# A change to a kernel

A Trainium2 kernel in raw Bass. Each change is traced through the code before it is run; then its result is given, and at the end why.

## The inputs

From the reference program:

~~~python
kernel_name = 'mk_vit_tower_cls_d1_tok_img4096_r4_efc593'
~~~

The reference program's inputs, by name, type and shape:

~~~text
x: float32 [64, 128, 64, 2]
cls_tok: float32 [1, 1, 1024]
L0_tok_log_dt: float32 [128]
L0_tok_B: float32 [128, 64, 2]
L0_tok_inv_A_real: float32 [128, 64]
L0_tok_A_imag: float32 [128, 64]
L0_attn_w_down: float32 [128, 1024]
L0_attn_b_down: float32 [128]
L0_attn_w_up: float32 [1024, 128]
L0_attn_b_up: float32 [1024]
L0_attn_gate1: float32 []
L0_attn_hy_in_w: float32 [552, 128]
L0_attn_hy_conv_w: float32 [288, 1, 7]
L0_attn_hy_conv_b: float32 [288]
L0_attn_hy_dt_bias: float32 [4]
L0_attn_hy_A_log: float32 [4]
L0_attn_hy_D: float32 [4]
L0_attn_hy_fcD_w: float32 [4, 256]
L0_attn_hy_norm_w: float32 [256]
L0_attn_hy_out_w: float32 [128, 256]
L0_ffn_base_W: float32 [1024, 1024]
L0_ffn_base_b: float32 [1024]
L0_ffn_router_W: float32 [15, 1024]
L0_ffn_router_b: float32 [15]
L0_ffn_A: float32 [8, 16, 1024]
L0_ffn_B: float32 [8, 1024, 16]
L0_ffn_expert_map: int32 [15]
~~~

## The kernel

This version passes the check below. Parts that the changes do not touch are left out, as marked.

~~~python
from contextlib import ExitStack
import numpy as np
import concourse.bass as bass
from concourse import mybir
F32 = mybir.dt.float32
F32R = mybir.dt.float32r
I32 = mybir.dt.int32
ALU = mybir.AluOpType
ACT = mybir.ActivationFunctionType
AX = mybir.AxisListType
P = 128
PI = float(np.pi)
# ... lines 13 to 17 left out
class Step:
    def __init__(self, sem, per, unit=1):
        self.sem, self.per, self.unit = sem, per, unit
    def after(self, eng, n, j=None):
# ... lines 22 to 24 left out
        eng.wait_ge(self.sem, (n * self.per + j) * self.unit)
def build(nc, x, cls_tok, log_dt, tok_B, inv_A_real, A_imag, w_down, b_down, w_up, b_up, gate1, in_w,
          conv_w, conv_b, dt_bias, A_log, hy_D, fcD_w, norm_w, out_w, base_W, base_b, router_W, router_b,
          lora_A, lora_B, expert_map, out, pairs=64):
    CS, NHT, NST, _ = x.shape
    DM, HID = w_down.shape
    KC = HID // P
    DIN = out_w.shape[1]
    NH = A_log.shape[0]
    HD = DIN // NH
    DST = (conv_w.shape[0] - DIN) // 2
    TAPS = conv_w.shape[2]
    NE, RK, _ = lora_A.shape
    NR = router_W.shape[0]
    FW = HID + P + NR + 1
    HALF = HID // 2
# ... lines 41 to 47 stand in the diff
        def sb(name, shape, dt=F32, ctx=None):
            return (ctx or keep).enter_context(nc.sbuf_tensor(name, shape, dt))
        def sem(name):
            return keep.enter_context(nc.semaphore(name))
# ... lines 52 to 55 left out
        Dbc = lone[:, 10:14]
# ... lines 57 to 79 left out
        wu_hi = sb("wu_hi", [P, HID], F32R)
        wu_lo = sb("wu_lo", [P, HID], F32R)
        lb_hi = sb("lb_hi", [P, HID], F32R)
        lb_lo = sb("lb_lo", [P, HID], F32R)
# ... lines 84 to 99 stand in the diff
        cb = sb("cb", [P, 2])
        cwb = sb("cwb", [P, TAPS])
        TP, TJR, TSR = slice(0, 16), slice(16, 32), slice(32, 35)
# ... lines 103 to 105 left out
        T = sb("T", [P, 2, HID])
        HB = sb("HB", [P, 2, HID])
# ... lines 108 to 112 left out
        TB = sb("TB", [P, 2, 2, NTAB])
        with ExitStack() as early:
# ... lines 115 to 121 stand in the diff
        fall = sb("fall", [P, HCH, NL])
        omt, sig, alp, bet = (sb(n, [P, NHT]) for n in ("omt", "sig", "alp", "bet"))
        lst = sb("lst", [P, NL])
# ... lines 125 to 130 stand in the diff
        banks += [bXYZ[:, 512 * k:512 * (k + 1)] for k in range(3)]
        stage += [HB[:, k, :] for k in range(2)]
        NS = len(stage)
        pieces = [("d", 0), ("b", 0)] + [("w", o) for o in range(4)] + [("u", 0)] + [("w", o) for o in range(4, KC)] + \
                 [("A", 0), ("r", 0)]
        s_ld = [sem(f"s_ld{i}") for i in range(NS)]
# ... lines 137 to 140 left out
        def weight_job(n, g):
            kind, o = pieces[n]
            rows = NR if kind == "r" else P
            ks = slice(4 * g, 4 * g + 4)
            src = [stage[n % NS][0:rows, (4 * g + k) * P:(4 * g + k + 1) * P] for k in range(4)]
# ... lines 146 to 150 left out
            hi, lo = (wu_hi, wu_lo) if kind == "u" else (lb_hi, lb_lo)
            hi, lo = (w[:, 512 * g:512 * g + 512].rearrange("p (a b) -> p a b", a=4) for w in (hi, lo))
# ... lines 153 to 194 left out
        def products(pool, c):
# ... lines 196 to 198 left out
            ib, ia, rb = frac[:, :, 0:16], frac[:, :, 16:32], fall[:, :, 0:16]
# ... lines 200 to 203 left out
            TT(rb, Vr, be, ALU.mult).then_inc(s_tab, 1)
# ... lines 205 to 208 left out
            TT(Vi, rb, ia, ALU.subtract).then_inc(s_tab, 1)
# ... lines 210 to 213 left out
        with ExitStack() as tmp:
            def ts(name, shape, dt=F32):
                return sb(name, shape, dt, tmp)
# ... lines 217 to 219 left out
            fc_s = ts("fc_s", [NH, DIN])
            ow_s = ts("ow_s", [P, DIN])
            nw = ts("nw", [P, 2])
            alog = ts("alog", [P, NH])
            gate = ts("gate", [P, 1])
            gt0 = ts("gt0", [P, 1])
# ... lines 226 to 232 stand in the diff
            ai_s = ts("ai_s", [P, NST])
            ar_s = ts("ar_s", [P, NST])
            b_s = ts("b_s", [P, NST, 2])
# ... lines 236 to 245 left out
            def tsem(name):
                return tmp.enter_context(nc.semaphore(name))
            s_small = tsem("s_small")
# ... lines 249 to 255 stand in the diff
            jobs = [([inw_s[:, 2, :], inw_s[:, 3, :]], P, wx[:, :].rearrange("p (a b) -> p a b", a=2), None, 1.0, -1),
# ... lines 257 to 270 stand in the diff
            def _(sp):
                def small(dst, src):
                    sp.dma_start(dst, src).then_inc(s_small, 16)
                sp.dma_start(ldt[:, :], log_dt.unsqueeze(0).broadcast_to([P, NHT])).then_inc(s_first, 16)
# ... lines 275 to 285 left out
                small(nw[:, 0:1], norm_w[0:P].unsqueeze(1))
                small(nw[:, 1:2], norm_w[P:DIN].unsqueeze(1))
                cwr = conv_w.rearrange("c a k -> c (a k)")
# ... lines 289 to 296 stand in the diff
                small(alog[:, :], A_log.unsqueeze(0).broadcast_to([P, NH]))
                small(Dbc[:, :], hy_D.unsqueeze(0).broadcast_to([P, NH]))
                small(bdn[:, :], b_down.unsqueeze(1))
                small(gate[:, :], gate1.broadcast_to([P, 1]))
                sp.wait_ge(s_zero, 3)
                for k in range(2):
                    small(bc_s[32 * k:32 * k + DST, :], in_w[2 * DIN + DST * k:2 * DIN + DST * (k + 1), :])
                    for r0 in (32 * k, 64 + 32 * k):
                        small(cwb[r0:r0 + DST, :], cwr[DIN + DST * k:DIN + DST * (k + 1), :])
                        small(cbb[r0:r0 + DST, :], conv_b[DIN + DST * k:DIN + DST * (k + 1)].unsqueeze(1))
                n = pieces.index(("b", 0))
# ... lines 308 to 313 stand in the diff
                keep_tables(sp, 0)
            @block.gpsimd
            def _(pool):
# ... lines 317 to 336 left out
                pool.iota(lst_i[:, 0:16], pattern=[[1, 16]], base=0, channel_multiplier=0).then_inc(s_consts, 1)
                pool.iota(lst_i[:, 16:32], pattern=[[16, 16]], base=0, channel_multiplier=0).then_inc(s_consts, 1)
# ... lines 339 to 350 stand in the diff
                pool.memset(U[:, :, :, :], 0.0)
# ... lines 352 to 359 left out
                pool.wait_ge(s_small, 16 * NSMALL)
# ... lines 361 to 384 left out
            def _(act):
# ... lines 386 to 402 left out
                falls(act, 0)
# ... lines 404 to 410 stand in the diff
                    act.activation(dst, cols, ACT.Copy, scale=scale).then_inc(s_first_hi, 1)
            @block.vector
            def _(dve):
# ... lines 414 to 431 left out
                for k, src in enumerate((ai_s[:, :], ar_s[:, :], b_s[:, :, 0], b_s[:, :, 1])):
                    dve.tensor_copy(dup[:, k, :, :], src.unsqueeze(2).broadcast_to([P, NST, 2])).then_inc(s_dup, 1)
# ... lines 434 to 511 left out
                put("al", STT(V["al"], V["t1"], odcm2[:, 0:1], V["al"], ALU.mult, ALU.add))
                after("be0")
# ... lines 514 to 522 stand in the diff
                link(dve.reciprocal(al1[:, :], gate[:, :]))
                link(TS(be1[:, :], al1[:, :], -1.0, 1.0, ALU.mult, ALU.add))
# ... lines 525 to 527 left out
        carried = nc.dram_tensor("carried", (TILES, P, HID + P), F32, kind="Internal").ap()
# ... lines 529 to 537 left out
        CX = sb("CX", [P, 2, 4, CS])
        CB = sb("CB", [P, 2, CS])
        XS = sb("XS", [P, 2 * 4 * CS])
        BT = sb("BT", [DST, 4 * CS])
        CT = sb("CT", [DST, 4 * CS])
# ... lines 543 to 549 left out
        GTS = sb("GTS", [P, 2, P], F32R)
# ... lines 551 to 555 left out
        XD = sb("XD", [P, 2 * NH, HD])
        GT = sb("GT", [P, P])
        SP16 = {n: sb("sp_" + n, [P, 2, 2, NH]) for n in ("x", "a", "u", "z", "w", "p", "dt", "aa")}
        DD = sb("DD", [P, 2 * NH])
# ... lines 560 to 567 left out
        bO = banks[0:3]
        bR = banks[2]
        SPLIT = (0, C1, C2, HID)
        RH, RL = HC, HC + P
        HT = slice(HC + FW - HID, HC + FW - HID + P)
# ... lines 573 to 589 stand in the diff
            c, unit = c if isinstance(c, tuple) else (c, 1)
            S[n] = Step(sem(n), c, unit)
        stored = [sem("stored_even"), sem("stored_odd")]
        carry = [sem("carry_even"), sem("carry_odd")]
# ... lines 594 to 601 left out
        def inc(ins, name):
            ins.then_inc(S[name].sem, S[name].unit)
        def wait(eng, n, **at):
            for name, j in at.items():
                S[name].after(eng, n, j)
        def apart(eng):
            eng.nop(nofuse=True)
        def active(i, lag, count):
            return (not isinstance(i, int)) or 0 <= i - lag < count
        def v3(ap, b):
            return ap.rearrange("p (a b) -> p a b", b=b)
# ... lines 613 to 619 stand in the diff
        RING2 = (bO[0], bR)
        assert JOBS == JOBS_FROM[-1]
# ... lines 622 to 636 left out
        with nc.Block() as block:
            @block.sync
            def _(sp):
                def body(i, p):
# ... lines 641 to 644 left out
                    if isinstance(i, int) and i == CLS:
                        wait(sp, i - 2, xh1=1)
                        wait_carry(sp, i - 2, p)
                        sp.dma_start(T[:, p, :], cls_tok[0].broadcast_to([P, HID])).then_inc(S["cls_in"].sem, 16)
                    if active(i, 5, TILES):
                        store(i - 5, 1 - p)
                    if active(i, 3, TILES):
                        src = at(carried, i - 3)
                        wait_carry(sp, i - 3, 1 - p)
                        wait(sp, i - 4, tr2=2)
# ... lines 655 to 658 left out
                        inc(sp.dma_start(XM[:, :], src[:, HID:HID + P]), "fetched")
                    if active(i, 0, TILES):
                        dst = at(carried, i)
# ... lines 662 to 668 stand in the diff
                        keep_tables(sp, chunk_at(i))
                    if isinstance(i, int) and i == CHUNKS - 2:
# ... lines 671 to 678 left out
                def load_x(t, p):
                    wait(sp, t - 2, xt=1, xswap=1, v1=1, wr=1, v2=1, wi=2)
                    apart(sp)
                    if isinstance(t, int) and t <= CHUNKS:
                        sp.wait_ge(s_kept, 16 * (2 * t // HCH + 1))
                    tb = tables[t] if isinstance(t, int) else tables[bass.ds(t, 1)].rearrange("a f b k -> (a f) b k")
                    sp.dma_start(TB[:, p, :, :], tb).then_inc(x_in[p], 16)
                    for b in range(2):
                        h = t * 2 + b
                        src = x[:, h, :, :].rearrange("c n r -> c (n r)") if isinstance(t, int) \
                            else x[:, bass.ds(h, 1), :, :].rearrange("c a n r -> c (a n r)")
                        sp.dma_start(XI[CS * b:CS * (b + 1), p, :], src).then_inc(x_in[p], 16)
                def store(t, p):
                    wait(sp, t, fin=4)
                    apart(sp)
                    if isinstance(t, int) and t == CLS:
                        sp.dma_start(out[:, 0, :], HB[0:CS, p, :]).then_inc(stored[p], 16)
                        return
                    for b in range(2):
                        row = t * 2 + b + 1
                        dst = out[:, row, :] if isinstance(t, int) else out[:, bass.ds(row, 1), :].rearrange("c a d -> c (a d)")
                        sp.dma_start(dst, HB[CS * b:CS * (b + 1), p, :]).then_inc(stored[p], 16)
                iterations(sp, body)
                sp.wait_ge(stored[0], 16 * (CLS + 1))
                sp.wait_ge(stored[1], 16 * CLS)
# ... lines 704 to 712 stand in the diff
                    def swap():
                        if A:
# ... lines 715 to 731 left out
                    def shift_none():
                        if A:
                            wait(pool, i, xtc=1)
                            wait(pool, i - 1, km=2)
                            apart(pool)
                            inc(pool.tensor_copy(W[:, :, 0, :], XTC[:, 0, :, :]), "wi")
                    def gram_back():
                        if G:
                            wait(pool, r, g4=2)
                            wait(pool, r - 1, ns=1)
                            dtB = SP16["dt"][:, 1, :, :].unsqueeze(3).broadcast_to([P, 2, NH, CS])
                            inc(pool.tensor_tensor(NB[:, :, :].rearrange("p (a h) t -> p a h t", a=2),
# ... lines 744 to 750 stand in the diff
                    def root_y():
                        if G:
# ... lines 753 to 755 left out
                    def root_1():
                        if A1:
                            wait(pool, i, st1=4)
                            wait(pool, i - 1, xh1=1, sd1=1)
                            inc(pool.tensor_tensor(RS1[:, :], VE1[:, :], half_neg[:, 0:1], ALU.pow), "rs1")
                    def deviation_1():
                        if A1:
                            wait(pool, i, rs1=1)
                            wait(pool, i - 1, tt=1)
                            apart(pool)
                            inc(pool.tensor_scalar(SD1[:, :], RS1[:, :], 1.0, 1.0, ALU.mult, ALU.add), "sd1")
                    def carry_h():
                        if A1:
# ... lines 769 to 774 stand in the diff
                            wait(pool, td - 1, xh2=1)
                            inc(pool.tensor_tensor(RS2[:, :], VE2[:, :], half_neg[:, 0:1], ALU.pow), "rs2")
                    def decays_back(part):
                        if H:
                            wait(pool, q, asp=2)
                            wait(pool, r, seg=1)
                            inc(pool.tensor_tensor(RB[:, part, :, :], m_gt[:, :].unsqueeze(1).broadcast_to([P, 2 * NH, CS]),
                                                   decays(1, part), ALU.mult), "rb")
                    def add_bc(s):
                        if H:
                            wait(pool, q, cbm=s)
# ... lines 786 to 791 stand in the diff
                    shift_imag()
                    shift_none()
# ... lines 794 to 801 left out
                    root_2()
                    decays_back(0)
# ... lines 804 to 809 stand in the diff
            @block.scalar
            def _(act):
                def copy(dst, src, name, scale=1.0):
                    inc(act.activation(dst, src, ACT.Copy, scale=scale), name)
                def body(i, p):
                    A, A1 = active(i, 0, CLS), active(i, 0, TILES)
                    D, E = active(i, 4, TILES), active(i, 5, TILES)
                    H, G = active(i, 1, TILES + 2), active(i, 2, TILES + 2)
                    q, r, td, te = i - 1, i - 2, i - 4, i - 5
# ... lines 819 to 827 left out
                    def weight_hi(j):
                        job = job_at(i, j)
                        if job:
                            k, src, m, hi, lo = job
# ... lines 832 to 834 left out
                    def conv_first(c):
                        if H:
                            wait(act, q, pin=1 if c < 2 else 3)
                            wait(act, q - 1, trx=1, gram=1)
                            if c < 2:
                                src = bX[:, :].rearrange("p (c g t) -> p c g t", c=2, g=4)[:, c]
                                inc(act.activation(CX[:, c], src, ACT.Identity, bias=cb[:, c:c + 1],
                                                   scale=cw[:, c, TAPS - 1:TAPS]), "conv0")
                            else:
                                src = bY[:, 0:2 * CS].rearrange("p (g t) -> p g t", g=2)
# ... lines 845 to 865 left out
                    def norm_1():
                        if A1:
                            wait(act, i, nm1=1, rs1=1)
                            wait(act, i - 1, tr1=2)
                            inc(act.activation(H0[:, :], T[:, p, :], ACT.Identity, bias=NM1[:, 0:1], scale=RS1[:, 0:1]), "xh1")
                    def norm_2():
                        if D:
                            wait(act, td, nm2=1, rs2=1, h1=2)
                            inc(act.activation(T2[:, :], HB[:, p, :], ACT.Identity, bias=NM2[:, 0:1], scale=RS2[:, 0:1]), "xh2")
                    def gated_hi():
                        if D:
                            wait(act, td, gt=1)
                            wait(act, td - 1, up=2)
                            copy(GTS[:, 0, :], GT[:, :], "gth")
                    def keep_x():
                        if A:
                            wait(act, i, xt=1)
                            wait(act, i - 1, wr=1, wi=2)
                            copy(XTC[:, :, :, :].rearrange("p a b c -> p (a b c)"), bK[:, 0:256], "xtc")
                    def keep_xs():
# ... lines 886 to 892 stand in the diff
                            inc(act.activation(EX[:, :, :].rearrange("p a b -> p (a b)"), bZ[:, :], ACT.Exp), "ex")
                    def keep_h(b, h):
                        if A:
                            wait(act, i, km=b + 1)
                            wait(act, i - 2, xh1=1)
                            wait_carry(act, i - 2, p)
                            copy(T[CS * b:CS * (b + 1), p, HALF * h:HALF * (h + 1)], bK[CS * h:CS * (h + 1), :], "hev")
                    def exp_router():
                        if E:
                            wait(act, te, sm=2)
                            wait(act, te - 1, sm=NSM)
                            inc(act.activation(EL[:, :], LG[:, :], ACT.Exp, bias=NM[:, 0:1], accum_out=SE[:, 0:1]), "se")
                    def squares(a):
                        if G:
                            wait(act, r, yz=1)
                            wait(act, r - 1, ms=1)
                            if a:
                                wait(act, r, sq=1)
                            inc(act.activation(SQ[:, :], v3(XD[:, :, :].rearrange("p a b -> p (a b)"), 256)[:, a, :],
                                               ACT.Square, accum_out=SSQ[:, a:a + 1]), "sq")
                    def keep_y():
                        if G:
                            wait(act, r, tyn=1, mm=1)
# ... lines 916 to 953 left out
                    def gelu():
# ... lines 955 to 1009 left out
            def _(dve):
                TT, TS, STT = dve.tensor_tensor, dve.tensor_scalar, dve.scalar_tensor_tensor
                def body(i, p):
                    A, A1 = active(i, 0, CLS), active(i, 0, TILES)
                    D, E = active(i, 4, TILES), active(i, 5, TILES)
                    H, G = active(i, 1, TILES + 2), active(i, 2, TILES + 2)
                    q, r, td, te = i - 1, i - 2, i - 4, i - 5
                    xd = XD[:, :, :].rearrange("p a b -> p (a b)")
# ... lines 1018 to 1024 left out
                    def weight_lo(j):
                        job = job_at(i, j)
                        if job:
                            k, src, m, hi, lo = job
# ... lines 1029 to 1031 left out
                    def conv(s, c):
                        if H:
# ... lines 1034 to 1037 left out
                            src = bX[:, :].rearrange("p (c g t) -> p c g t", c=2, g=4)[:, c]
# ... lines 1039 to 1077 left out
                    def kernel_p():
                        if A:
                            wait_x(dve, i, p)
                            wait(dve, i - 1, km=2)
# ... lines 1082 to 1087 left out
                    def shift_real():
                        if A:
                            wait(dve, i, xtc=1)
                            wait(dve, i - 1, km=2)
                            inc(TT(W[:, :, 1:4, :], XTC[:, 0, :, :].unsqueeze(2).broadcast_to([P, 2, 3, CS]),
                                   TB[:, p, :, TSR].unsqueeze(3).broadcast_to([P, 2, 3, CS]), ALU.mult), "wr")
                    def shift_sum():
                        if A:
                            wait(dve, i, wi=1, wr=1)
# ... lines 1097 to 1105 stand in the diff
                            else:
                                ins = TT(GB[:, :, 0:CS - 1], gr[:, :, 1:CS],
                                         m_gt[:, 0:CS - 1].unsqueeze(1).broadcast_to([P, 2, CS - 1]), ALU.mult)
# ... lines 1109 to 1119 stand in the diff
                            wait(dve, r - 1, outp=1, mm=1)
                            dtF = SP16["dt"][:, 0, :, :].unsqueeze(3).broadcast_to([P, 2, NH, CS])
                            inc(TT(NF[:, :, :].rearrange("p (a h) t -> p a h t", a=2),
                                   GF[:, :, :].unsqueeze(2).broadcast_to([P, 2, NH, CS]), dtF, ALU.mult), "nf")
                    def gram_sum():
                        if G:
                            wait(dve, r, nf=1, nb=1)
                            inc(TT(NF[:, :, :], NF[:, :, :], NB[:, :, :], ALU.add), "ns")
                    def mix_matrix():
                        if G:
                            wait(dve, r, ns=1, ex=1)
                            wait(dve, r - 1, yy=1)
                            inc(TT(Mt[:, :, :], NF[:, :, :], EX[:, :, :], ALU.mult), "mm")
                    def add_skip():
                        if G:
                            wait(dve, r, yy=1, xd=1)
                            inc(TT(xd, bX[:, :], xd, ALU.add), "y1")
                    def times_z():
                        if G:
                            wait(dve, r, y1=1, sz=1)
# ... lines 1140 to 1241 left out
                    def shift_2():
                        if D:
                            wait(dve, td, rs2=1)
                            wait(dve, td - 1, xh2=1)
                            inc(STT(NM2[:, :], MV2[:, 0:1], -1.0, RS2[:, 0:1], ALU.mult, ALU.mult), "nm2")
                    def split_lo(g):
                        if D:
                            wait(dve, td, xhi=g + 1)
                            wait(dve, td - 2, o=3)
                            ks = slice(4 * g, 4 * g + 4)
                            inc(TT(XLO[:, p, ks, :], v3(bT[:, :], P), XHI[:, p, ks, :].bitcast(F32), ALU.subtract), "xlo")
                    def decays_forth(part):
                        if H:
                            wait(dve, q, asp=part + 1)
                            wait(dve, r, seg=1)
                            inc(TT(RF[:, part, :, :], m_lt[:, :].unsqueeze(1).broadcast_to([P, 2 * NH, CS]),
                                   decays(0, part), ALU.mult), "rf")
                    def split_decays(part):
                        if H:
                            if part == 0:
                                wait(dve, q, dtc=NDT)
                                wait(dve, r, rb=2, rf=2)
                                inc(dve.tensor_copy(AS[:, 0], SP16["aa"][:, :, :, :]), "asp")
                            else:
                                wait(dve, q, asp=1)
# ... lines 1267 to 1280 stand in the diff
                    weight_lo(2)
# ... lines 1282 to 1363 left out
            def _(pe):
                mm, tr = pe.matmul, pe.transpose
                def body(i, p):
                    A, A1 = active(i, 0, CLS), active(i, 0, TILES)
                    D, E = active(i, 4, TILES), active(i, 5, TILES)
                    H, G = active(i, 1, TILES + 2), active(i, 2, TILES + 2)
                    q, r, td, te = i - 1, i - 2, i - 4, i - 5
                    u = U[:, 1 - p, :, :].rearrange("p a t -> p (a t)")
# ... lines 1372 to 1378 stand in the diff
                            k, src, m, hi, lo = job
# ... lines 1380 to 1389 left out
                    def ffn(c0, c1, bank, ks):
# ... lines 1391 to 1397 stand in the diff
                            if a == 0:
# ... lines 1399 to 1406 stand in the diff
                        if E:
# ... lines 1408 to 1414 stand in the diff
                            wait(pe, te, hw=1, fin=1)
                            inc(tr(bR[:, HT], HW[:, :], ident[:, :]), "trh")
                    def lora(h):
                        if E:
                            wait(pe, te, hwl=1)
# ... lines 1420 to 1424 left out
                    def up(h):
                        if D:
                            if h == 0:
                                bT_free(UP)
                            else:
                                if A:
                                    wait(pe, i, hev=4)
# ... lines 1432 to 1440 stand in the diff
                        if D:
                            if g == 0:
                                wait(pe, td, xh2=1)
                                bT_free(TURN_D)
                            else:
                                wait(pe, td, xlo=1)
# ... lines 1447 to 1449 left out
                    def turn_a(g):
                        if A1:
                            if g == 0:
                                wait(pe, i, xh1=1)
                                bT_free(TURN_A)
                            else:
                                wait(pe, i, xte=1)
# ... lines 1457 to 1459 left out
                    def bT_free(user):
                        if user == TURN_D:
                            wait(pe, min(i, CLS) if isinstance(i, int) else i, xte=2)
# ... lines 1463 to 1480 left out
                    def down():
# ... lines 1482 to 1497 left out
                    def project_x():
                        if H:
                            u_ready()
                            wait(pe, r, y1=1)
# ... lines 1502 to 1504 left out
                    def project_bc():
                        if H:
                            wait(pe, min(q, TILES - 1) if isinstance(i, int) else q, gelu=1)
                            wait(pe, r, u2=1)
                            wait(pe, td, gt=1)
# ... lines 1510 to 1512 left out
                    def project_z():
                        if H:
                            wait(pe, min(q, TILES - 1) if isinstance(i, int) else q, gelu=1)
                            wait(pe, r, yte=1, u2=1)
                            wait(pe, td, gt=1)
# ... lines 1518 to 1520 left out
                    def u_ready():
                        wait(pe, min(q, TILES - 1) if isinstance(i, int) else q, gelu=1)
# ... lines 1523 to 1541 stand in the diff
                        if G:
                            wait(pe, r, rf=2, rb=2, sz=1)
# ... lines 1544 to 1546 left out
                                             dec[:, n % 2, NH * a:NH * (a + 1), :].rearrange("p h t -> p (h t)"),
                                             start=(n == 0), stop=(n == 3))
# ... lines 1549 to 1555 stand in the diff
                                    rows = slice(CS * b, CS * (b + 1))
                                    ins = mm(bX[rows, HD * k:HD * (k + 1)], Mt[rows, k, :], XS[rows, HD * k:HD * (k + 1)],
                                             start=True, stop=True)
                            inc(ins, "yy")
                    def turn_y():
                        if G:
                            wait(pe, r, yn=2, ex=1)
                            for c in range(2):
                                for a in range(2):
                                    ins = tr(bZ[:, (2 * c + a) * P:(2 * c + a + 1) * P],
                                             XD[:, NH * a + 2 * c:NH * a + 2 * c + 2, :].rearrange("p a b -> p (a b)"),
                                             ident[:, :])
# ... lines 1568 to 1574 stand in the diff
                            inc(ins, "outp")
                    weights_made()
# ... lines 1577 to 1649 left out
def kernel(**inputs):
# ... lines 1651 to 1660 left out
    steps, rows, states, _ = inputs["x"].shape
# ... lines 1662 to 1666 left out
~~~

## The check

Each version is built for the chip and then run in the instruction-level simulator with its race detector on. The run must end, and the outputs must be finite and agree with the reference within bounds. A version can fail by a data race, a semaphore race, a deadlock, NaN or inf, wrong values, a read of memory that it has not written, or a refusal by the build. The simulator fills memory that was never written with NaN and refuses most reads of bytes that still belong to an earlier tile.

## Change 1, to the kernel above

~~~diff
--- before.py
+++ after.py
@@ -41,7 +41,6 @@
     C1, C2 = 392, 784
     HC = HID - C2
     BCP = 64
-    UP_ROWS, BASE_ROWS = slice(0, 64), slice(64, P)
     TILES = pairs + 1
     CLS = pairs
     with ExitStack() as keep:
@@ -84,16 +83,15 @@
         wx = sb("wx", [P, DIN])
         wbc = sb("wbc", [P, BCP])
         wz = sb("wz", [P, DIN + 2 * NH])
+        fcT = sb("fcT", [P, 2, NH])
         owT = sb("owT", [P, 2, DM])
-        idfc = sb("idfc", [P, P + 2 * NH])
-        ident = idfc[:, NH:NH + P]
+        ident = sb("ident", [P, P])
         earlier = sb("earlier", [P, P], F32R)
         later = sb("later", [P, P], F32R)
         m_lt = sb("m_lt", [P, CS])
         m_gt = sb("m_gt", [P, CS])
-        up_sel = sb("up_sel", [P, P], F32R)
-        base_sel = sb("base_sel", [P, P], F32R)
-        biases = sb("biases", [P, HID], F32R)
+        up_rows = sb("up_rows", [P, HID])
+        base_rows = sb("base_rows", [P, HID])
         rbias = sb("rbias", [P, NR])
         onehot = sb("onehot", [P, NE, NR])
         cw = sb("cw", [P, 2, TAPS])
@@ -115,7 +113,7 @@
             stage = [sb(f"stage{k}", [P, HID], F32, early)[:, :] for k in range(4)]
         XHI = sb("XHI", [P, 2, KC, P], F32R)
         XLO = sb("XLO", [P, 2, KC, P], F32R)
-        HCH = 16
+        HCH = 8
         CHUNKS = NHT // HCH
         tab = sb("tab", [P, HCH, NTAB])
         frac = sb("frac", [P, HCH, NL])
@@ -125,6 +123,7 @@
         lsp = sb("lsp", [P, NL])
         x_in = [sem("x_in_even"), sem("x_in_odd")]
         s_kept, s_near, s_turn, s_sin, s_exp, s_vals, s_tab = (sem(n) for n in ("s_kept", "s_near", "s_turn", "s_sin", "s_exp", "s_vals", "s_tab"))
+        s_rows = sem("s_rows")
         s_wt, s_hi, s_lo = sem("s_wt"), sem("s_hi"), sem("s_lo")
         banks = [keep.enter_context(nc.psum_tensor(f"bank{i}", [P, 512], F32)) for i in range(5)]
         bXYZ = keep.enter_context(nc.psum_tensor("bXYZ", [P, 1536], F32))
@@ -226,7 +225,6 @@
             emap = ts("emap", [P, NR], I32)
             emf = ts("emf", [P, NR])
             ones = ts("ones", [P, P])
-            bias_s = ts("bias_s", [P, HID])
             earlier0 = ts("earlier0", [P, P])
             later0 = ts("later0", [P, P])
             evm = ts("evm", [P, NST])
@@ -249,7 +247,6 @@
             s_first, s_tables, s_onehot = tsem("s_first"), tsem("s_tables"), tsem("s_onehot")
             s_pool, s_dve, s_act = tsem("s_pool"), tsem("s_dve"), tsem("s_act")
             s_zero, s_masks, s_consts = tsem("s_zero"), tsem("s_masks"), tsem("s_consts")
-            s_bias, s_sel = tsem("s_bias"), tsem("s_sel")
             s_dup, s_par, s_tdt, s_exps = tsem("s_dup"), tsem("s_par"), tsem("s_tdt"), tsem("s_exps")
             s_sg, s_om, s_trig = tsem("s_sg"), tsem("s_om"), tsem("s_trig")
             s_albe, s_chain, s_first_wt, s_first_hi = tsem("s_albe"), tsem("s_chain"), tsem("s_first_wt"), tsem("s_first_hi")
@@ -257,14 +254,13 @@
                     ([inw_s[:, 0, :], inw_s[:, 1, :]], P, wz[:, 0:DIN].rearrange("p (a b) -> p a b", a=2), None, 1.0, -1),
                     ([bc_s[0:BCP, :]], BCP, wbc[:, 0:BCP].unsqueeze(1), None, 1.0, -1),
                     ([dt_s[:, :]], 2 * NH, wz[:, DIN:DIN + 2 * NH].unsqueeze(1), None, 1.0, -1),
-                    ([fc_s[:, 0:P]], NH, idfc[:, 0:NH].unsqueeze(1), None, 1.0, -1),
-                    ([fc_s[:, P:DIN]], NH, idfc[:, NH + P:P + 2 * NH].unsqueeze(1), None, 1.0, -1),
+                    ([fc_s[:, 0:P], fc_s[:, P:DIN]], NH, fcT[:, :, :], None, 1.0, -1),
                     ([ow_s[:, 0:P]], P, owT[:, 0:1, :], None, nw[:, 0:1], -1),
                     ([ow_s[:, P:DIN]], P, owT[:, 1:2, :], None, nw[:, 1:2], -1)]
             for g in range(2):
                 src, m, dst, _ = weight_job(0, g)
                 jobs.append((src, m, dst, None, 1.0, 0))
-            RING, SMALL_JOBS = 4, 8
+            RING, SMALL_JOBS = 4, 7
             NSMALL = 29
             block = tmp.enter_context(nc.Block())
             @block.sync
@@ -289,8 +285,6 @@
                 for c in range(2):
                     small(cw[:, c, :], cwr[c * P:(c + 1) * P, :])
                     small(cb[:, c:c + 1], conv_b[c * P:(c + 1) * P].unsqueeze(1))
-                small(bias_s[UP_ROWS, :], b_up.unsqueeze(0).broadcast_to([64, HID]))
-                small(bias_s[BASE_ROWS, :], base_b.unsqueeze(0).broadcast_to([64, HID]))
                 small(rbias[:, :], router_b.unsqueeze(0).broadcast_to([P, NR]))
                 small(emap[:, :], expert_map.unsqueeze(0).broadcast_to([P, NR]))
                 small(dtb[:, :], dt_bias.unsqueeze(0).broadcast_to([P, NH]))
@@ -308,6 +302,8 @@
                 st4 = stage[n].rearrange("p (a e r) -> p a e r", a=KC, e=NE)
                 for e in range(NE):
                     sp.dma_start(st4[:, :, e, :], lora_B[e].rearrange("(a p) r -> p a r", p=P)).then_inc(s_ld[n], 16)
+                for rows, src in ((up_rows, b_up), (base_rows, base_b)):
+                    sp.dma_start(rows[:, :], src.unsqueeze(0).broadcast_to([P, HID])).then_inc(s_rows, 16)
                 sp.wait_ge(s_tab, 6)
                 for t in range(2):
                     sp.dma_start(TB[:, t, :, :], tab[:, 2 * t:2 * t + 2, :]).then_inc(x_in[t], 16)
@@ -339,12 +335,6 @@
                 for k, s in enumerate((512, 256, 768)):
                     pool.iota(lst_i[:, 32 + k:33 + k], pattern=[[1, 1]], base=s,
                               channel_multiplier=0).then_inc(s_consts, 1)
-                for sel in (up_sel, base_sel):
-                    pool.memset(sel[:, :].bitcast(F32), 0.0).then_inc(s_sel, 1)
-                pool.wait_ge(s_sel, 2)
-                for k, (sel, row) in enumerate(((up_sel, 0), (up_sel, 32), (base_sel, 64), (base_sel, 96))):
-                    pool.memset(sel[row:row + 1, :].bitcast(F32), 1.0).then_inc(s_sel, 1)
-                    pool.wait_ge(s_sel, 3 + k)
                 pool.memset(half_neg[:, :], -0.5)
                 pool.memset(GF[:, :, :], 0.0)
                 pool.memset(GB[:, :, :], 0.0)
@@ -404,7 +394,6 @@
                 act.wait_ge(s_small, 16 * NSMALL)
                 act.activation(alog[:, :], alog[:, :], ACT.Exp).then_inc(s_exps, 1)
                 act.activation(gt0[:, :], gate[:, :], ACT.Exp, scale=-1.0).then_inc(s_exps, 1)
-                act.activation(biases[:, :], bias_s[:, :], ACT.Copy).then_inc(s_bias, 1)
                 for k, (src, m, dst, lo, scale, n) in enumerate(jobs):
                     act.wait_ge(s_first_wt, k + 1)
                     cols = banks[k % RING][:, 0:len(src) * m].rearrange("p (a b) -> p a b", b=m)
@@ -514,9 +503,6 @@
                 STT(V["be"], V["t1"], evc2m[:, 0:1], V["be"], ALU.mult, ALU.add).then_inc(s_albe, 1)
                 after("al")
                 values(dve, 0)
-                dve.wait_ge(s_bias, 1)
-                for lo in (slice(32, 64), slice(96, P)):
-                    TT(biases[lo, :], bias_s[lo, :], biases[lo, :].bitcast(F32), ALU.subtract)
                 dve.wait_ge(s_exps, 3)
                 link(TS(negA[:, :], alog[:, :], -1.0, None, ALU.mult))
                 link(TS(gate[:, :], gt0[:, :], 1.0, None, ALU.add))
@@ -573,17 +559,16 @@
         bK = banks[3]
         bT = banks[4]
         bX, bY, bZ = banks[5], banks[6], banks[7]
-        G0, QW = 264, P + NH
-        xf = bXYZ[:, 512 - 2 * QW:512 + 2 * QW].rearrange("p (a k) -> p a k", a=2)
+        FC0 = 2 * CS
         ZW, Z0 = DIN + 2 * NH, 512 - CS * 4 - 2 * NH
         zd = bXYZ[:, 512 + Z0:512 + Z0 + 2 * ZW].rearrange("p (a k) -> p a k", k=ZW)
         NCONV, NDT, NSM = 2 * (TAPS - 1), 13, 8
         per = dict(cls_in=(1, 16), xswap=1, xt=1, xtc=1, wr=1, wi=2, wsum=1, v1=1, v2=1, vsum=1,
-                   km=2, hev=4, st1=4, rs1=1, sd1=1, nm1=1, xh1=1, tt=1, tr1=2, xte=2, down=1, gelu=1,
+                   km=2, hev=4, st1=4, rs1=1, sd1=1, nm1=1, xh1=1, tt=2, tr1=2, xte=2, down=1, gelu=1,
                    pin=3, xms=1, conv0=4, conv=NCONV, cbm=TAPS - 1, cbc=TAPS - 1, dtc=NDT, asp=2, edt=1, xs=5, sz=1, trx=1, gram=1, xse=1,
-                   rf=2, rb=2, seg=1, ex=1, g4=2, dd=2, nf=1, nb=1, ns=1, mm=1, xd=1, yy=1, y1=1, yz=1, sq=2,
+                   rf=2, rb=2, seg=1, ex=1, g4=2, dd=1, nf=1, nb=1, ns=1, mm=1, xd=1, yy=1, y1=1, yz=1, sq=2,
                    ms=1, rs=1, yn=2, tyn=1, yte=1, outp=1, u2=1, gt=1, gth=1, gtl=1,
-                   fetched=(2, 16), up=2, h1=2, st2=4, rs2=1, nm2=1, xh2=1, tr2=2, xhi=2, xlo=2,
+                   fetched=(2, 16), up=2, h1=2, st2=4, rs2=1, nm2=1, xh2=1, hb=1, tr2=2, xhi=2, xlo=2,
                    rt=1, sm=NSM, se=1, hw=1, trh=1, hwe=1, hwl=1, o=3, fin=4)
         S = {}
         for n, c in per.items():
@@ -613,7 +598,7 @@
         def decays(d, part):
             return AS[:, part, d, :, :].bitcast(F32).rearrange("p a h -> p (a h)").unsqueeze(2) \
                 .broadcast_to([P, 2 * NH, CS])
-        LOOP_FROM, LOOP_TO, LAST = 8, CLS - 2, TILES + 5
+        LOOP_FROM, LOOP_TO, LAST = 16, CLS - 2, TILES + 5
         assert CLS % 2 == 0 and LOOP_TO > LOOP_FROM
         JOBS, JOBS_FROM = 2 * (len(pieces) - 1), (0, 4, 10, 17, 24)
         JOBS_END, LOADS = len(JOBS_FROM) - 1, ((6, 9), (9, 12), (12, 13))
@@ -662,7 +647,7 @@
                         wait(sp, i, gelu=1)
                         apart(sp)
                         sp.dma_start(dst[:, HID:HID + P], U[:, p, 0, :]).then_inc(carry[p], 16)
-                        wait(sp, i, tt=1)
+                        wait(sp, i, tt=2)
                         apart(sp)
                         sp.dma_start(dst[:, 0:HID], T[:, p, :]).then_inc(carry[p], 16)
                     if chunk_at(i):
@@ -704,9 +689,9 @@
             @block.gpsimd
             def _(pool):
                 def body(i, p):
-                    A, A1, D = active(i, 0, CLS), active(i, 0, TILES), active(i, 4, TILES)
+                    A, A1, D, E = active(i, 0, CLS), active(i, 0, TILES), active(i, 4, TILES), active(i, 5, TILES)
                     H, G = active(i, 1, TILES + 2), active(i, 2, TILES + 2)
-                    q, r, td = i - 1, i - 2, i - 4
+                    q, r, td, te = i - 1, i - 2, i - 4, i - 5
                     def table_products():
                         if chunk_at(i):
                             products(pool, chunk_at(i))
@@ -744,7 +729,7 @@
                                                    GB[:, :, :].unsqueeze(2).broadcast_to([P, 2, NH, CS]), dtB, ALU.mult), "nb")
                     def skip():
                         if G:
-                            wait(pool, r, xse=1, dd=2)
+                            wait(pool, r, xse=1, dd=1)
                             wait(pool, r - 1, yn=2, tyn=1)
                             inc(pool.tensor_tensor(XD[:, :, :], v3(XS[:, :], HD),
                                                    DD[:, :].unsqueeze(2).broadcast_to([P, 2 * NH, HD]), ALU.mult), "xd")
@@ -769,6 +754,16 @@
                             wait(pool, i, sd1=1, nm1=1, xh1=1)
                             apart(pool)
                             inc(pool.tensor_scalar(T[:, p, :], T[:, p, :], SD1[:, 0:1], NM1[:, 0:1], ALU.mult, ALU.add), "tt")
+                    def carry_bias():
+                        if A1:
+                            wait(pool, i, tt=1)
+                            if isinstance(i, int) and i == 0:
+                                pool.wait_ge(s_rows, 32)
+                            inc(pool.tensor_tensor(T[:, p, :], T[:, p, :], up_rows[:, :], ALU.add), "tt")
+                    def base_bias():
+                        if E:
+                            wait(pool, te, xh2=1)
+                            inc(pool.tensor_tensor(HB[:, 1 - p, :], HB[:, 1 - p, :], base_rows[:, :], ALU.add), "hb")
                     def root_2():
                         if D:
                             wait(pool, td, st2=4)
@@ -786,6 +781,7 @@
                             if s > 1:
                                 wait(pool, q, cbc=s - 1)
                             inc(pool.tensor_tensor(CB[:, :, s:CS], CB[:, :, s:CS], CM[:, s % 3, :, 0:CS - s], ALU.add), "cbc")
+                    base_bias()
                     swap()
                     kernel_q()
                     gram_back()
@@ -804,6 +800,7 @@
                     add_bc(6)
                     deviation_1()
                     carry_h()
+                    carry_bias()
                     decays_back(1)
                     table_products()
                 iterations(pool, body)
@@ -886,7 +883,7 @@
                         if G:
                             wait(act, r, trx=1)
                             wait(act, r - 1, xd=1)
-                            copy(v3(XS[:, :], DIN), xf[:, :, NH:NH + DIN], "xse")
+                            copy(XS[:, :], bX[:, :], "xse")
                     def exp_decays():
                         if G:
                             wait(act, r, seg=1)
@@ -1097,9 +1094,9 @@
                             inc(TT(W[:, :, 1:4, :], W[:, :, 1:4, :], WI[:, :, :, :], ALU.add), "wsum")
                     def gram(d):
                         if G:
-                            wait(dve, r, gram=1, xse=1)
+                            wait(dve, r, gram=1)
                             wait(dve, r - 1, nb=1, nf=1)
-                            gr = bY[:, G0:G0 + 2 * CS].rearrange("p (a c) -> p a c", a=2)
+                            gr = bY[:, 0:2 * CS].rearrange("p (a c) -> p a c", a=2)
                             if d == 0:
                                 ins = TT(GF[:, :, 1:CS], gr[:, :, 0:CS - 1],
                                          m_lt[:, 1:CS].unsqueeze(1).broadcast_to([P, 2, CS - 1]), ALU.mult)
@@ -1109,11 +1106,10 @@
                             inc(ins, "g4")
                     def skip_scale():
                         if G:
-                            wait(dve, r, xse=1)
+                            wait(dve, r, gram=1)
                             wait(dve, r - 1, xd=1)
-                            inc(TT(v3(DD[:, :], NH), xf[:, :, 0:NH], Dbc[:, :].unsqueeze(1).broadcast_to([P, 2, NH]), ALU.add), "dd")
-                            wait(dve, r, dd=1)
-                            inc(TT(v3(DD[:, :], NH), xf[:, :, NH + DIN:2 * QW], v3(DD[:, :], NH), ALU.add), "dd")
+                            inc(TT(DD[:, :].rearrange("p (a h) -> p a h", a=2), v3(bY[:, FC0:FC0 + 2 * NH], NH),
+                                   Dbc[:, :].unsqueeze(1).broadcast_to([P, 2, NH]), ALU.add), "dd")
                     def gram_forth():
                         if G:
                             wait(dve, r, g4=2)
@@ -1267,14 +1263,14 @@
                                 inc(TT(AS[:, 1], SP16["aa"][:, :, :, :], AS[:, 0].bitcast(F32), ALU.subtract), "asp")
                     def final(h):
                         if E:
-                            wait(dve, te, o=h + 1)
+                            wait(dve, te, o=h + 1, hb=1)
                             if h == 2:
                                 wait(dve, te, fin=1)
                             c = slice(SPLIT[h], SPLIT[h + 1])
                             inc(TT(HB[:, 1 - p, c], bO[h][:, 0:SPLIT[h + 1] - SPLIT[h]], HB[:, 1 - p, c], ALU.add), "fin")
                     def add_base():
                         if E:
-                            wait(dve, te, rt=1)
+                            wait(dve, te, rt=1, hb=1)
                             inc(TT(HB[:, 1 - p, C2:HID], bR[:, 0:HC], HB[:, 1 - p, C2:HID], ALU.add), "fin")
                     weight_lo(0)
                     weight_lo(1)
@@ -1372,7 +1368,7 @@
                     def warm(n):
                         if isinstance(i, int) and i <= JOBS_END:
                             for _ in range(4):
-                                mm(bO[1][:, :], up_sel[:, :], biases[:, 0:512], start=True, stop=True)
+                                mm(bO[1][:, 0:P], ident[:, :], ident[:, :], start=True, stop=True)
                     def weight_turn(j):
                         job = job_at(i, j)
                         if job:
@@ -1391,7 +1387,7 @@
                         for k in ks:
                             for n, (xs_, ws) in enumerate(((XHI, w_hi), (XHI, w_lo), (XLO, w_hi))):
                                 ins = mm(bank[:, 0:c1 - c0], xs_[:, 1 - p, k, :], ws[:, k, c0:c1],
-                                         start=(c0 == C2 and k == 0 and n == 0), stop=(c0 == C2 and k == KC - 1 and n == 2))
+                                         start=(k == 0 and n == 0), stop=(c0 == C2 and k == KC - 1 and n == 2))
                         return ins
                     def route(a, b):
                         if E:
@@ -1399,8 +1395,6 @@
                                 wait(pe, te, xlo=2)
                                 wait(pe, te - 1, hwl=1, fin=4)
                             ins = ffn(C2, FW, bR, range(a, b))
-                            if a == 0:
-                                mm(bR[:, 0:HC], base_sel[:, :], biases[:, C2:HID], start=False, stop=False)
                             if b == KC:
                                 inc(ins, "rt")
                     def bases(h, a, b):
@@ -1408,7 +1402,6 @@
                             if a == 0:
                                 wait(pe, te, xlo=2)
                                 wait(pe, te - 1, fin=h + 2)
-                                mm(bO[h][:, 0:C1], base_sel[:, :], biases[:, C1 * h:C1 * (h + 1)], start=True, stop=False)
                             ffn(C1 * h, C1 * (h + 1), bO[h], range(a, b))
                     def turn_h():
                         if E:
@@ -1432,9 +1425,8 @@
                                 else:
                                     wait(pe, min(i - 1, CLS), gelu=1)
                             c, bU = slice(HALF * h, HALF * (h + 1)), (bT, bK)[h]
-                            mm(bU[:, :], up_sel[:, :], biases[:, c], start=True, stop=False)
                             wait(pe, td, gtl=1)
-                            mm(bU[:, :], GTS[:, 0, :], wu_hi[:, c], start=False, stop=False)
+                            mm(bU[:, :], GTS[:, 0, :], wu_hi[:, c], start=True, stop=False)
                             mm(bU[:, :], GTS[:, 1, :], wu_hi[:, c], start=False, stop=False)
                             inc(mm(bU[:, :], GTS[:, 0, :], wu_lo[:, c], start=False, stop=True), "up")
                     def turn_d(g):
@@ -1523,19 +1515,24 @@
                         wait(pe, r - 1, u2=1)
                     def turn_xs():
                         if G:
+                            wait(pe, r, xs=1, conv=NCONV)
+                            for a in range(2):
+                                for c in range(2):
+                                    ins = tr(bX[:, (2 * a + c) * P:(2 * a + c + 1) * P],
+                                             CX[:, c, 2 * a:2 * a + 2, :].rearrange("p g t -> p (g t)"), ident[:, :])
+                            inc(ins, "trx")
+                    def grams():
+                        if G:
                             wait(pe, r, dtc=1, xs=5, conv=NCONV, sz=1)
                             for a in range(2):
                                 for c in range(2):
-                                    ins = mm(xf[:, a, QW * c:QW * (c + 1)], CX[:, c, 2 * a:2 * a + 2, :].rearrange("p g t -> p (g t)"),
-                                             idfc[:, NH * c:NH * c + QW], start=True, stop=True)
-                            inc(ins, "trx")
-                    def grams():
-                        if G:
-                            wait(pe, r, dtc=1, xs=5, conv=NCONV, sz=1)
+                                    mm(bY[:, FC0 + NH * a:FC0 + NH * (a + 1)],
+                                       CX[:, c, 2 * a:2 * a + 2, :].rearrange("p g t -> p (g t)"),
+                                       fcT[:, c, :], start=(c == 0), stop=(c == 1))
                             for a in range(2):
                                 for b in range(2):
                                     c = slice(P * a + CS * b, P * a + CS * (b + 1))
-                                    ins = mm(bY[CS * b:CS * (b + 1), G0 + CS * a:G0 + CS * (a + 1)], BT[:, c], CT[:, c],
+                                    ins = mm(bY[CS * b:CS * (b + 1), CS * a:CS * (a + 1)], BT[:, c], CT[:, c],
                                              start=True, stop=True)
                             inc(ins, "gram")
                     def decay_sums():
@@ -1549,7 +1546,7 @@
                             inc(ins, "seg")
                     def mix():
                         if G:
-                            wait(pe, r, mm=1, xse=1, dd=2)
+                            wait(pe, r, mm=1, xse=1)
                             apart(pe)
                             for k in range(2 * NH):
                                 for b in range(2):
@@ -1568,7 +1565,7 @@
                             inc(ins, "tyn")
                     def project_out():
                         if G:
-                            wait(pe, r, yte=1, g4=2, dd=2)
+                            wait(pe, r, yte=1, g4=2, dd=1)
                             yt = YT[:, :, :].rearrange("p a b -> p (a b)")
                             for c in range(2):
                                 ins = mm(bY[:, 0:256], owT[:, c, :], yt[:, 256 * c:256 * (c + 1)], start=(c == 0), stop=(c == 1))
~~~

### Trace

1. The hunks in order.
 - Constants `UP_ROWS, BASE_ROWS` go.
 - SBUF: `idfc`, `up_sel`, `base_sel`, `biases` go; `fcT`, `ident`, `up_rows`, `base_rows` come.
 - `HCH` 16 to 8. New kept semaphore `s_rows`.
 - Temporary `bias_s` goes; semaphores `s_bias`, `s_sel` go.
 - `jobs`: two `fc_s` jobs become one into `fcT`; `SMALL_JOBS` 8 to 7; `NSMALL = 29` stays as a context line.
 - SP: two `small(bias_s...)` loads go; two loads to `up_rows`/`base_rows` come, on `s_rows`.
 - Pool: selector memsets go. ACT: `biases` copy goes. DVE: low-part subtraction goes.
 - PSUM views: `xf`, `G0` go; `FC0 = 2 * CS`. `per`: `tt=2`, `dd=1`, `hb=1`.
 - `LOOP_FROM` 8 to 16. SP stores T after `tt=2`.
 - Pool gains `carry_bias`, `base_bias`; `skip` waits `dd=1`.
 - ACT `keep_xs` reads `bX`; DVE `gram`, `skip_scale`, `final`, `add_base` change.
 - PE: `warm`, `ffn` start flag, bias matmuls removed, `turn_xs`, `grams`, `mix`, `project_out` change.

2. Space: does the growth fit? With KC = 8 (two groups of four `ks`), HID = 1024. Removed per partition: idfc (128+8)*4 = 544, selectors 1024, biases 4096, total 5664. Added: ident 512, fcT 32, two rows tensors 8192, total 8736. Growth is 3072. `tab`, `frac` and `fall` lose eight rows each; with at least 35 columns (`TSR` ends at 35) that is at least 3*8*35*4 = 3360. The kept total shrinks, and `tmp` loses another 4096.

3. Setup jobs. The list is now wx, wz, wbc, dt, fcT, owT, owT: seven, matching `SMALL_JOBS` 7. The fcT job has two sources of m = NH, so `cols` is `[P, 2, NH]`, equal to `fcT[:, :, :]`. Ring slots are `banks[k % 4]`, with nine jobs. The PE lines that feed them are left out. Shapes agree.

4. Setup loads: does `s_small` still reach its waits? `small` does `sp.dma_start(dst, src).then_inc(s_small, 16)`. The printed waits are `pool.wait_ge(s_small, 16 * NSMALL)` and `act.wait_ge(s_small, 16 * NSMALL)`, that is 464. Printed calls before the change: nw 2; cw and cb over two c, 4; bias_s 2; rbias, emap, dtb 3; alog, Dbc, bdn, gate 4; then for each of two k one bc_s and, over two r0, a cwb and a cbb, 10. That is 25.
 The left-out stretch must load `inw_s`, `dt_s`, `fc_s` and `ow_s`; one call each gives 29, exactly the constant.

5. Is another count possible? Fewer than 29 in the passing version would leave the 464 waits unmet. More than 29 would let Pool and ACT pass while some loads were still in flight. The Trainium skill's DMA page says only the full 16 of a DMA means its data landed, and that DMAs sharing a semaphore can fill one another's counts, so an early wait would cover unspecified loads; the race check would object. So 29 is the count before.

6. After the change the two bias_s calls are gone and nothing replaces them on `s_small`: the new loads end in `.then_inc(s_rows, 16)`. Count is 27, so `s_small` tops out at 27*16 = 432. `act.wait_ge(s_small, 464)` stands before `act.activation(alog...)` and before the jobs loop, so `s_exps` and `s_first_hi` stop. Pool is held at its own 464 wait, and DVE stops at `dve.wait_ge(s_exps, 3)`, since ACT never issues the two Exp behind its 464 wait that increment `s_exps`. The first block cannot end. This is a certain hang on every schedule.

7. Table chunks. CHUNKS = 128/8 = 16 with NHT = 2*pairs = 128, and LOOP_FROM = 16, so chunk work stays in unrolled trips. Tile t waits for `16 * (2 * t // 8 + 1)`: t = 4 needs 32, t = 16 needs 80. Beyond t = 16 cover would have to come from the `i == CHUNKS - 2` branch, whose body is left out. The two initial TB loads read `tab` rows 0 to 3, inside 8.

8. `carry_bias`. It waits `tt=1` of tile i, after `carry_h`; at i = 0 it also waits `s_rows` 32, the full total of both loads. SP's T store waits `tt=2`. `deviation_1` waits `(i-1)*2+1`, which is `carry_h` of the earlier tile, the last printed reader of SD1 there. All three lines agree.

9. `base_bias`. At trip i it touches `HB[:, 1-p]`, tile i-5's slot, after `xh2` of that tile. ACT's `norm_2` ran at trip i-1 with `HB[:, p]` of that parity, the same slot. `xh2` itself waits `nm2` and `rs2`, so the statistics reads are behind it. `final` and `add_base` wait `hb=1`, and the store waits `fin=4`. At trip 5 the wait is on tile 0, at the last trip on CLS. It needs nothing from the current trip, so standing first on Pool closes no cycle. Both operands are SBUF, legal for Pool.

10. PSUM. fc products land in bY at columns 128 to 135, the Grams at 0 to 127. Each `start` clears written-bits across the bank, but each a's pair finishes before the next group starts, so no partial sum is lost. `project_out` overwrites bY only after `g4=2, dd=1`, whose readers are `gram` and `skip_scale`. `turn_xs` writes all of bX after `conv=NCONV`, and `keep_xs` waits `trx=1`.

11. The removed bias matmuls. `up` now opens with `start=True` on its first product, and `ffn` with `start=(k == 0 and n == 0)`, so every bank is reset before accumulating. The removed s_bias and s_sel waits guarded only removed tensors.

12. Forecast: the bias rework itself looks ordered, but `NSMALL = 29` was left while two of its increments went away. Pool and ACT would wait for 464 with 432 available, in the setup block, before any tile runs. A hang is expected first.

Verdict before the run: it deadlocks (chance of passing: 4 in 100).

### Result

The version deadlocked.

~~~text
DeadlockException: Deadlock detected!
simulate(): machine quiescent with 50 timeline(s) still parked — deadlock:
  core 0 I-141: parked on SemWait { wait: SyncWait { sync_type: semaphore, id: 119, ant_name: Some("s_small"), wait_mode: sem_ge_imm, wait_value: Some(464), wait_reg: None }, receive_overhead_ns: 35 }
  core 0 I-171: parked on SemWait { wait: SyncWait { sync_type: semaphore, id: 119, ant_name: Some("s_small"), wait_mode: sem_ge_imm, wait_value: Some(464), wait_reg: None }, receive_overhead_ns: 29 }
[cut]
~~~

## Trying a fix

Step 6 found this fault: I-141 and I-171 are parked on `s_small` with wait_value 464, which is `16 * NSMALL` with 29, while 27 loads give 432. The message is cut before the other parked lines. The count must follow the two removed `bias_s` loads; the new ones rightly count on `s_rows`.

~~~diff
--- before.py
+++ after.py
@@ -262,5 +262,5 @@
                 jobs.append((src, m, dst, None, 1.0, 0))
             RING, SMALL_JOBS = 4, 7
-            NSMALL = 29
+            NSMALL = 27
             block = tmp.enter_context(nc.Block())
             @block.sync
~~~

With 27 the waits ask for 432, which the remaining small loads reach exactly, so they still cover every load. The exact total rests on four likely calls among left-out lines. The new risk is a fault hidden behind the first block: smaller table chunks with `HCH = 8`, the doubled `tt` count in unprinted waits, or the new users of bX and bY. The printed waits for `tt`, `hb` and `dd` agree, so a pass is expected. Chance of passing: 85 in 100.

The patched version passed the check.

The run confirms that `NSMALL = 27` ends the setup block and that the simulator finds no further fault; the patched version was not run on a chip. The patch cures the fault, since the waits again ask for every small load, and it gives up no part of the change. The four unprinted loads were a guess in the try. The hunks for the bias adds, the table chunks and the PSUM views passed only together, so none is proven alone.

## Why change 1 failed

The rule is arithmetic in the code: a `wait_ge` above everything the program will ever add is never met. Before the change the same wait lines were protected by the two `bias_s` loads, which made up the full count.

A chip would hang as well (not run): the Trainium skill's page on debugging hangs lists unsatisfiable semaphore waits as a cause.

The trace in hindsight. The forecast of a hang was right, and step 6 decided it. The recount in step 4 holds: 2 + 4 + 2 + 3 + 4 + 10 = 25 printed calls before the change.

Step 4 supposed one load each for `inw_s`, `dt_s`, `fc_s` and `ow_s` in left-out lines. The pass at 27 supports four loads there, though not which ones. Step 5's statement that the race check would object to a larger count was not run.

Step 7 left the table chunks beyond t = 16 to a left-out body. The patched version, with only `NSMALL` altered, passed, which settles that for the simulator, as it does the ordering in steps 8 to 11.

To carry over. When a change adds, removes or moves increments of a counted semaphore, recount the increments it now gets against the hand-written constant in its waits, even where that constant appears only as an unchanged context line.
